# Hyperbolic transformer block with attention, MLP and condition-driven modulation

A Trainium2 kernel in Tile, and a series of changes to it. Each change is traced through the code, then its result is given.

The kernel walks over groups of four 128-row tiles; each group runs `attention(g)` and then `mlp(g, x1)`, with scale, shift and gate rows computed once from `cond` and kept in DRAM tiles. Apart from the constants set up at the start, every instruction is first recorded, alone or with others, as an `Op` in a `Plan`, whose `add` derives dependencies from overlapping regions in the log of each tile, the scratch tags `ja` and `jd` left out. `Plan.run` is a list scheduler: it offers an op when its dependencies have ended in a time model, and starts it when every tile it opens finds a slot under its tag's `bufs`. `issue` emits the ops in that order, and the tile framework adds the semaphores that the order calls for. Matmuls and transposes go to PSUM tags `bank` and `dbl`; ACT, DVE and POOL share the elementwise work, and all transfers are issued from SP.

## The inputs

The reference program's inputs, by name, type and shape:

~~~text
x: float32 [128, 64, 256]
cond_1024: float32 [128, 256]
L0_cond_w_q: float32 [256, 256]
L0_cond_b_q: float32 [256]
L0_cond_w_k: float32 [256, 256]
L0_cond_b_k: float32 [256]
L0_cond_w_v: float32 [256, 256]
L0_cond_b_v: float32 [256]
L0_cond_w_o: float32 [256, 256]
L0_cond_b_o: float32 [256]
L0_cond_w_f1: float32 [256, 1024]
L0_cond_b_f1: float32 [1024]
L0_cond_w_f2: float32 [1024, 256]
L0_cond_b_f2: float32 [256]
L0_cond_w_ada: float32 [256, 1536]
L0_cond_b_ada: float32 [1536]
~~~

## The kernel

This version passes the check below.

~~~python
import heapq
import math
from contextlib import ExitStack
import concourse.bass as bass
import concourse.tile as tile
from concourse import mybir
from concourse.masks import make_identity
from concourse._compat import with_exitstack
F32 = mybir.dt.float32
AF = mybir.ActivationFunctionType
ALU = mybir.AluOpType
AX = mybir.AxisListType
MAXT = 0.9999899864196777
A = math.atanh(MAXT)
EPS = 1e-7
EPS2 = EPS * EPS
LN_EPS = 1e-6
SCL = 2.0**-16
RSCL = 2.0**-8
SMALL = 0.25
TANH_M = 7.90531110763549805**2
TANH_A = [
    -2.76076847742355e-16, 2.00018790482477e-13, -8.60467152213735e-11, 5.12229709037114e-08,
    1.48572235717979e-05, 6.37261928875436e-04, 4.89352455891786e-03,
]
TANH_B = [1.19825839466702e-06, 1.18534705686654e-04, 2.26843463243900e-03, 4.89352518554385e-03]
def _beta(a, b):
    return math.exp(math.lgamma(a) + math.lgamma(b) - math.lgamma(a + b))
class Buf:
    def __init__(self, ap, tag, bufs, space):
        self.ap, self.tag, self.bufs, self.space = ap, tag, bufs, space
        self.psum = space == "psum"
        self.log = []
        self.users = 0
        self.seq = None
class Op:
    __slots__ = ("ways", "eng", "fn", "occ", "key", "deps", "bufs", "n", "start", "end", "nbytes")
class Plan:
    def __init__(self, nc, tc):
        self.nc, self.tc = nc, tc
        self.ops, self.byname, self.tags = [], {}, {}
        self.key = 0
        self.open = None
    def tile(self, pool, shape, tag, name, bufs, dtype=F32, space="sbuf"):
        ap = pool.tile(shape, dtype, tag=tag, name=name, bufs=bufs)
        b = Buf(ap, tag, bufs, space)
        self.byname[ap.tensor.name] = b
        t = self.tags.setdefault(tag, [])
        b.seq = len(t)
        t.append(b)
        return ap
    def region(self, ap):
        b = self.byname.get(ap.tensor.name)
        if b is None:
            return None
        dims = ap.ap
        step = dims[0][0]
        off = int(ap.offset)
        full = b.ap.ap[0][0]
        p0, lo = divmod(off, full)
        hi = lo + 1 + sum(s * (n - 1) for s, n in dims[1:])
        if b.psum:
            lo, hi = lo // 512 * 512, (hi + 511) // 512 * 512
        return b, p0, p0 + dims[0][1], lo, hi
    def add(self, ways, ins, outs, reserve=(), nbytes=0):
        if self.open is not None:
            (eng, fn, occ, lat, _), = ways
            assert eng == self.open[0]
            self.open[1].append(fn)
            self.open[2] += occ
            self.open[3].extend(ins)
            self.open[4].extend(outs)
            self.open[5] = lat
            return
        op = Op()
        op.ways, op.eng, op.key, op.nbytes = ways, ways[0][0], (self.key, len(self.ops)), nbytes
        op.deps, op.bufs, op.n, op.fn = set(), [], len(self.ops), None
        seen = set()
        for ap, write in [(a, False) for a in ins] + [(a, True) for a in outs]:
            r = self.region(ap)
            if r is None:
                continue
            b, p0, p1, lo, hi = r
            if b.tag in ("ja", "jd"):
                continue
            for q0, q1, l, h, w, o in b.log:
                if o is not op and p0 < q1 and q0 < p1 and lo < h and l < hi:
                    if write or w or (b.psum and (len(ways) > 1 or len(o.ways) > 1 or o.eng != op.eng)):
                        op.deps.add(o)
            b.log.append((p0, p1, lo, hi, write, op))
            if id(b) not in seen:
                seen.add(id(b))
                op.bufs.append(b)
        for ap in reserve:
            b = self.byname[ap.tensor.name]
            if id(b) not in seen:
                seen.add(id(b))
                op.bufs.append(b)
        for b in op.bufs:
            b.users += 1
        self.ops.append(op)
    def group(self, eng, reserve=()):
        plan = self
        class G:
            def __enter__(self):
                plan.open = [eng, [], 0.0, [], [], 0.0]
            def __exit__(self, *a):
                e, fns, occ, ins, outs, lat = plan.open
                plan.open = None
                plan.add([(e, lambda: [f() for f in fns], occ, lat, False)], ins, outs, reserve)
        return G()
    def run(self):
        ops = self.ops
        users = {}
        waits = {}
        left = {}
        for o in ops:
            waits[o] = len(o.deps)
            for d in o.deps:
                users.setdefault(d, []).append(o)
        live = {t: 0 for t in self.tags}
        nxt = {t: 0 for t in self.tags}
        started = set()
        for t in self.tags.values():
            for b in t:
                left[b] = b.users
        engines = ["PE", "DVE", "ACT", "POOL", "SP"]
        ready = {e: [] for e in engines}
        free = {e: 0.0 for e in engines}
        held_by = {"DVE": 0.0, "POOL": 0.0}
        events = []
        seq = 0
        def offer(o):
            for w in o.ways:
                heapq.heappush(ready[w[0]], (o.key, o.n, o, w))
        for o in ops:
            if not waits[o]:
                offer(o)
        now, done, dma = 0.0, 0, 0.0
        order = []
        def room(o):
            for b in o.bufs:
                if b in started:
                    continue
                if b.psum or b.tag[0] == "j":
                    if live[b.tag] + sum(1 for c in o.bufs if c.tag == b.tag and c not in started) > b.bufs:
                        return False
                elif nxt[b.tag] != b.seq or live[b.tag] >= b.bufs:
                    return False
            return True
        while done < len(ops):
            progress = False
            for e in engines:
                if free[e] > now + 1e-9:
                    continue
                held, pick = [], None
                h = ready[e]
                other = {"DVE": "POOL", "POOL": "DVE"}.get(e)
                while h:
                    it = heapq.heappop(h)
                    if it[2].fn is not None:
                        continue
                    if not room(it[2]):
                        held.append(it)
                        continue
                    if e == "DVE" and it[3][4] and held_by[other] > now + 0.05:
                        if pick is None:
                            pick = it
                        else:
                            held.append(it)
                        if len(held) < 12:
                            continue
                        break
                    if pick is not None:
                        held.append(pick)
                    pick = it
                    break
                for it in held:
                    heapq.heappush(h, it)
                if pick is None:
                    continue
                o, (o.eng, o.fn, o.occ, lat, lock) = pick[2], pick[3]
                for b in o.bufs:
                    if b not in started:
                        started.add(b)
                        live[b.tag] += 1
                        nxt[b.tag] = max(nxt[b.tag], b.seq + 1)
                o.start = now
                if lock:
                    o.start = max(now, held_by[other])
                    held_by[e] = o.start + o.occ
                free[e] = o.start + o.occ
                if o.nbytes:
                    dma = max(dma, now + 2.2) + o.nbytes / 250e3
                    o.end = dma + 0.3
                else:
                    o.end = free[e] + lat
                order.append(o)
                seq += 1
                heapq.heappush(events, (o.end, seq, 0, o))
                heapq.heappush(events, (free[e], seq, 1, None))
                progress = True
            if progress:
                continue
            if not events:
                stuck = [(o.key, o.eng, [(b.ap.tensor.name, b in started, live[b.tag]) for b in o.bufs]) for e in engines for _, _, o, _ in ready[e][:2]]
                held = {t: [b.ap.tensor.name for b in bs if b in started and left[b]] for t, bs in self.tags.items()}
                held = {t: h for t, h in held.items() if len(h) >= self.tags[t][0].bufs and len(self.tags[t]) > self.tags[t][0].bufs}
                raise RuntimeError(f"no order: {done} of {len(ops)}; {stuck} {held}")
            now = events[0][0]
            while events and events[0][0] <= now + 1e-9:
                _, _, kind, o = heapq.heappop(events)
                if kind:
                    continue
                done += 1
                for u in users.get(o, ()):
                    waits[u] -= 1
                    if not waits[u]:
                        offer(u)
                for b in o.bufs:
                    left[b] -= 1
                    if not left[b]:
                        live[b.tag] -= 1
        self.span = max(o.end for o in ops)
        self.order = order
        return order
    def issue(self):
        with self.tc.manual_schedule():
            for o in self.order:
                o.fn()
    @staticmethod
    def _n(ap):
        n = 1
        for s in ap.shape[1:]:
            n *= s
        return n
    def _ps(self, *aps):
        return any(self.byname[a.tensor.name].psum for a in aps if a.tensor.name in self.byname)
    def _dve(self, fn, n, rate, ins, lock, more=0.0):
        return ("DVE", fn, 0.068 + n / rate + more, 0.115, lock and not self._ps(*ins))
    def _pool(self, fn, occ):
        return ("POOL", fn, occ, 0.11, True)
    def _act_way(self, fn, n, more=0.0):
        return ("ACT", fn, 0.095 + n / 1240.0 + more, 0.13, False)
    def ts(self, out, in0, s1, s2=None, op0=ALU.mult, op1=None, eng="DVE"):
        n = self._n(out)
        ptr = [s for s in (s1, s2) if not isinstance(s, (int, float, type(None)))]
        kw = {} if op1 is None else {"op1": op1}
        ways = []
        for e in eng.split("/"):
            if e == "DVE":
                rate = 960.0 if self._ps(in0, out) else 1330.0
                fn = lambda: self.nc.vector.tensor_scalar(out, in0, s1, s2, op0, **kw)
                ways.append(self._dve(fn, n, rate, [in0, out], True, 0.025 * len(ptr) * (n > 64)))
            elif e == "POOL":
                if op1 is None:
                    fn = lambda: self.nc.gpsimd.tensor_scalar(out, in0, s1, 1.0, op0, ALU.mult)
                else:
                    fn = lambda: self.nc.gpsimd.tensor_scalar(out, in0, s1, s2, op0, op1)
                ways.append(self._pool(fn, 0.16 + n / 700.0))
            else:
                assert op0 == ALU.mult and op1 in (None, ALU.add)
                if op1 is None:
                    fn2 = lambda: self.nc.scalar.activation(out, in0, AF.Copy, scale=s1)
                else:
                    fn2 = lambda: self.nc.scalar.activation(out, in0, AF.Identity, scale=s1, bias=s2)
                ways.append(self._act_way(fn2, n, 0.05 * len(ptr)))
        self.add(ways, [in0] + ptr, [out])
    def tt(self, out, a, b, op, eng="DVE"):
        n = self._n(out)
        ways = []
        for e in eng.split("/"):
            if e == "DVE":
                fn = lambda: self.nc.vector.tensor_tensor(out, a, b, op)
                ways.append(self._dve(fn, n, 960.0, [a, b], True))
            else:
                fn2 = lambda: self.nc.gpsimd.tensor_tensor(out, a, b, op)
                ways.append(self._pool(fn2, 0.1 + n / 465.0))
        self.add(ways, [a, b], [out])
    def stt(self, out, a, s, b, op0, op1, accum=None):
        n = self._n(out)
        ptr = [] if isinstance(s, (int, float)) else [s]
        fn = lambda: self.nc.vector.scalar_tensor_tensor(
            out, a, s, b, op0, op1, **({} if accum is None else {"accum_out": accum})
        )
        more = 0.05 * len(ptr) * (n > 64) + (0.0 if accum is None else 0.07)
        self.add(
            [self._dve(fn, n, 960.0, [a, b], True, more)], [a, b] + ptr, [out] + ([] if accum is None else [accum])
        )
    def recip(self, out, a):
        n = self._n(out)
        self.add([self._dve(lambda: self.nc.vector.reciprocal(out, a), n, 150.0, [a], False)], [a], [out])
    def reduce(self, out, a):
        fn = lambda: self.nc.vector.tensor_reduce(out, a, AX.X, ALU.add)
        self.add([self._dve(fn, self._n(a), 960.0, [a], False)], [a], [out])
    def copy(self, out, a, eng="DVE"):
        n = self._n(out)
        ways = []
        for e in eng.split("/"):
            if e == "DVE":
                rate = 960.0 if self._ps(a) else 1330.0
                ways.append(self._dve(lambda: self.nc.vector.tensor_copy(out, a), n, rate, [a], True))
            else:
                ways.append(self._act_way(lambda: self.nc.scalar.activation(out, a, AF.Copy), n))
        self.add(ways, [a], [out])
    def bn(self, out, a):
        self.add([self._dve(lambda: self.nc.vector.bn_stats(out, a), self._n(a), 960.0, [a], False)], [a], [out])
    def act(self, out, a, func, scale=1.0, bias=None, accum=None):
        n = self._n(out)
        ptr = [s for s in (scale, bias) if s is not None and not isinstance(s, (int, float))]
        kw = {}
        if bias is not None:
            kw["bias"] = bias
        if accum is not None:
            kw["accum_out"] = accum
        fn = lambda: self.nc.scalar.activation(out, a, func, scale=scale, **kw)
        more = 0.04 * len(ptr) + (0.093 if accum is not None else 0.0)
        self.add([self._act_way(fn, n, more)], [a] + ptr, [out] + ([] if accum is None else [accum]))
    def mm(self, out, lhsT, rhs, start, stop):
        n, k = self._n(rhs), lhsT.shape[0]
        occ = 2 * max(n / 1200.0 + 0.002, 0.11) if k == 128 else 0.03
        if k == 128 and self._n(lhsT) == 32:
            occ = 0.25
        fn = lambda: self.nc.tensor.matmul(out, lhsT=lhsT, rhs=rhs, start=start, stop=stop)
        self.add([("PE", fn, occ, 0.2, False)], [lhsT, rhs], [out])
    def tr(self, out, a, ident):
        self.add([("PE", lambda: self.nc.tensor.transpose(out, a, ident), 0.12, 0.2, False)], [a, ident], [out])
    def dmas(self, pairs, nbytes):
        fn = lambda: [self.nc.sync.dma_start(out=o, in_=i) for o, i in pairs]
        self.add([("SP", fn, 0.5 * len(pairs), 0.0, False)], [i for _, i in pairs], [o for o, _ in pairs], nbytes=nbytes)
    def dma(self, out, in_, nbytes, after=None):
        fn = lambda: self.nc.sync.dma_start(out=out, in_=in_)
        self.add([("SP", fn, 0.5, 0.0, False)], [in_], [out], nbytes=nbytes)
        if after is not None:
            self.ops[-1].deps.add(after)
        return self.ops[-1]
@with_exitstack
def kernel_body(
    ctx: ExitStack,
    tc: tile.TileContext,
    x: bass.AP,
    cond: bass.AP,
    w_q: bass.AP,
    b_q: bass.AP,
    w_k: bass.AP,
    b_k: bass.AP,
    w_v: bass.AP,
    b_v: bass.AP,
    w_o: bass.AP,
    b_o: bass.AP,
    w_f1: bass.AP,
    b_f1: bass.AP,
    w_f2: bass.AP,
    b_f2: bass.AP,
    w_ada: bass.AP,
    b_ada: bass.AP,
    out: bass.AP,
):
    nc = tc.nc
    P = 128
    B, S, D = x.shape
    H = 16
    HD = D // H
    FF = w_f1.shape[1]
    NJ = FF // P
    NT = B * S // P
    G = 4
    NG = NT // G
    R = _beta(HD / 2, 0.5) / _beta(D / 2, 0.5)
    assert S == 64 and D == 256 and NT % G == 0 and G % 4 == 0
    assert math.sqrt(H) / R < 1.0
    const = ctx.enter_context(tc.tile_pool(name="const", bufs=1))
    wk = ctx.enter_context(tc.tile_pool(name="wk", bufs=2))
    sm = ctx.enter_context(tc.tile_pool(name="sm", bufs=2))
    dr = ctx.enter_context(tc.tile_pool(name="dr", bufs=1, space=bass.MemoryType.DRAM))
    ps = ctx.enter_context(tc.tile_pool(name="ps", bufs=4, space=bass.MemoryType.PSUM))
    pl = Plan(nc, tc)
    def T(shape, tag, name, bufs=2):
        return pl.tile(wk, shape, tag, name, bufs)
    def C(shape, name):
        return pl.tile(const, shape, name, name, 1)
    def small(shape, tag, bufs=2):
        return pl.tile(sm, shape, tag, tag, bufs)
    def bank(name):
        return pl.tile(ps, [P, 512], "bank", name, 4, space="psum")
    def dbl(name):
        return pl.tile(ps, [P, 1024], "dbl", name, 2, space="psum")
    nc.scalar.preload_act_table_set("natural_log_exp_and_others")
    ident = C([P, P], "ident")
    make_identity(nc, ident)
    ones = C([P, 1], "ones")
    nc.vector.memset(ones, 1.0)
    ones32, mean32 = C([P, 32], "ones32"), C([P, 1], "mean32")
    nc.vector.memset(ones32, 1.0)
    nc.vector.memset(mean32, 1.0 / 32)
    par = C([P, 2], "par")
    nc.vector.tensor_reduce(
        par, ident.rearrange("p (g e s) -> p e g s", e=2, s=HD), AX.XY, ALU.add
    )
    ves = [C([P, 2, H, HD + 1], f"ve{k}") for k in range(2)]
    for v in ves:
        nc.vector.memset(v, R)
    x_t = x.rearrange("(i a) s d -> (a s) i d", a=2)
    out_t = out.rearrange("(i a) s d -> (a s) i d", a=2)
    KB = 1024
    xs = {}
    def load_x(g):
        t = T([P, G, D], "x", f"x{g}", 2)
        for h in range(G // 4):
            i0 = g * G + 4 * h
            pl.dma(t[:, 4 * h : 4 * h + 4, :], x_t[:, i0 : i0 + 4, :], 512 * KB, rows.last if g else None)
        xs[g] = t
    def rsqrt_core(o, ss, tag, room=0):
        shape = list(ss.shape)
        room = [P, max(shape[1], room)] if len(shape) == 2 else shape
        e = small(room, tag + "e", 2)[:, : shape[1]]
        pl.act(e, ss, AF.Ln)
        pl.act(e, e, AF.Exp, scale=-0.5)
        t = small(room, tag + "t", 2)[:, : shape[1]]
        pl.tt(t, e, ss, ALU.mult)
        pl.stt(t, t, -0.5, e, ALU.mult, ALU.mult)
        pl.stt(o, t, 1.5, e, ALU.add, ALU.mult)
    def rsqrt_scaled(ss, tag):
        shape = list(ss.shape)
        m = small(shape, tag + "m", 2)
        pl.ts(m, ss, EPS2, SCL, ALU.max, ALU.mult)
        o = small(shape, tag + "o", 2)
        rsqrt_core(o, m, tag)
        return o
    def clip_factor(o, ss, tag):
        r = rsqrt_scaled(ss, tag)
        pl.ts(o, r, A * RSCL, 1.0, ALU.mult, ALU.min)
    def norm_scalars(st, tag, n, s, o, vv, room=0):
        def sc(k, bufs=1):
            return small([P, max(n, room)], tag + k, bufs)[:, :n]
        sm_, df, sv = sc("sm"), sc("df"), sc("sv")
        pl.tt(sm_, st[:, :, 1], st[:, :, 4], ALU.add)
        pl.tt(df, st[:, :, 1], st[:, :, 4], ALU.subtract)
        pl.tt(sv, st[:, :, 2], st[:, :, 5], ALU.add)
        s2 = sc("s2")
        pl.tt(s2, sm_, sm_, ALU.mult)
        pl.tt(df, df, df, ALU.mult)
        pl.stt(sv, df, D / 4.0, sv, ALU.mult, ALU.add)
        pl.stt(vv, s2, D / 4.0, sv, ALU.mult, ALU.add)
        m, rn = sc("m"), sc("rn")
        pl.ts(m, vv, EPS2, SCL, ALU.max, ALU.mult)
        rsqrt_core(rn, m, tag + "rn", room)
        nn, l1, l2, c, mm_, z = sc("nn"), sc("l1"), sc("l2"), sc("c"), sc("mm"), sc("z")
        pl.stt(nn, m, RSCL / SCL, rn, ALU.mult, ALU.mult)
        pl.ts(mm_, m, 1.0 / SCL, SMALL * SMALL, ALU.mult, ALU.min)
        pl.ts(nn, nn, MAXT, None, ALU.min)
        pl.ts(z, mm_, 1.0 / 11, None, ALU.mult)
        pl.act(l1, nn, AF.Ln, scale=1.0, bias=ones)
        pl.act(l2, nn, AF.Ln, scale=-1.0, bias=ones)
        for k in range(4, 0, -1):
            pl.stt(z, z, 1.0 / (2 * k + 1), mm_, ALU.add, ALU.mult)
        pl.tt(l1, l1, l2, ALU.subtract)
        pl.stt(l1, l1, 0.5 * RSCL, rn, ALU.mult, ALU.mult)
        pl.stt(z, z, 1.0, l1, ALU.add, ALU.subtract)
        pl.stt(z, nn, SMALL, z, ALU.is_lt, ALU.mult)
        pl.tt(c, z, l1, ALU.add)
        q, rq = sc("q"), sc("rq")
        pl.tt(q, c, c, ALU.mult)
        pl.stt(q, q, 1.0 / D, sv, ALU.mult, ALU.mult)
        pl.ts(q, q, LN_EPS, None, ALU.add)
        rsqrt_core(rq, q, tag + "rq", room)
        pl.tt(s, c, rq, ALU.mult)
        pl.stt(o, sm_, -0.5, s, ALU.mult, ALU.mult)
    def mobius_scalars(x2, wp, xpd, tag):
        def sc(k, bufs=1):
            return small([P, G], tag + k, bufs)
        p2 = wp[:, 1, :]
        r = rsqrt_scaled(wp, tag + "r")
        f, m = sc("f"), sc("m")
        pl.ts(f, r[:, 0, :], A * RSCL, 1.0, ALU.mult, ALU.min)
        pl.tt(m, f, f, ALU.mult)
        pl.tt(m, m, p2, ALU.mult)
        pl.ts(m, m, TANH_M, None, ALU.min)
        a_, b_ = TANH_A, TANH_B
        k, d = sc("k"), sc("d")
        pl.stt(k, m, a_[1] / a_[0], m, ALU.add, ALU.mult)
        pl.stt(d, m, b_[1] / b_[0], m, ALU.add, ALU.mult)
        for c in a_[2:6]:
            pl.stt(k, k, c / a_[0], m, ALU.add, ALU.mult)
        pl.stt(d, d, b_[2] / b_[0], m, ALU.add, ALU.mult)
        pl.ts(d, d, b_[3] / b_[0], b_[0] / a_[0], ALU.add, ALU.mult)
        rd = sc("rd")
        pl.recip(rd, d)
        pl.stt(k, k, a_[6] / a_[0], rd, ALU.add, ALU.mult)
        pl.tt(k, k, f, ALU.mult)
        pl.stt(k, r[:, 1, :], RSCL, k, ALU.mult, ALU.min)
        y2, xy = sc("y2"), sc("xy")
        pl.tt(y2, k, k, ALU.mult)
        pl.tt(y2, y2, p2, ALU.mult)
        pl.tt(xy, k, xpd, ALU.mult)
        t1, den = sc("t1"), sc("den")
        pl.stt(t1, xy, 2.0, y2, ALU.mult, ALU.add)
        pl.tt(den, x2, y2, ALU.mult)
        pl.stt(den, xy, 2.0, den, ALU.mult, ALU.add)
        pl.ts(den, den, 1.0, EPS, ALU.add, ALU.max)
        rq = sc("rq")
        pl.recip(rq, den)
        a, b = sc("a", 2), sc("b", 2)
        pl.stt(a, t1, 1.0, rq, ALU.add, ALU.mult)
        pl.stt(b, x2, 1.0, k, ALU.subtract, ALU.mult)
        pl.stt(b, b, -1.0, rq, ALU.mult, ALU.mult)
        return a, b
    cond_sb = T([P, D], "z", "cond_sb", 1)
    pl.dma(cond_sb, cond, 128 * KB)
    wada, bada, ada, behind = [], [], [], []
    for n, w in ((0, 512), (1, 1024)):
        wada.append([T([P, w], "yTm" if n else "hT", f"wada{n}{c}", 2 if n else NJ + 1) for c in range(2)])
    for n in range(3):
        bada.append(T([P, 512], "hT", f"bada{n}", NJ + 1))
        ada.append(T([P, 512], "hT", f"ada{n}", NJ + 1))
    for c in range(2):
        pl.dma(wada[0][c], w_ada[c * P : (c + 1) * P, 0:512], 256 * KB)
    load_x(0)
    pl.dma(bada[0], b_ada[0:512].partition_broadcast(P), 256 * KB)
    wqkv = C([P, 2, 3 * D], "wqkv")
    bqkv = C([P, 3 * D], "bqkv")
    wo = C([P, 2, D], "wo")
    bo = C([P, D], "bo")
    w1 = C([P, 2, FF], "w1")
    b1 = C([P, NJ], "b1")
    w2 = C([P, NJ, D], "w2")
    b2 = C([P, D], "b2")
    cols = [slice(k * D, (k + 1) * D) for k in range(3)]
    pl.dmas([(wqkv[:, :, c], w.rearrange("(c p) f -> p c f", p=P)) for c, w in zip(cols, (w_q, w_k, w_v))], 768 * KB)
    pl.dmas([(bqkv[:, c], b.partition_broadcast(P)) for c, b in zip(cols, (b_q, b_k, b_v))], 384 * KB)
    for c in range(2):
        behind.append(pl.dma(wada[1][c], w_ada[c * P : (c + 1) * P, 512 : 6 * D], 512 * KB))
    for n in (1, 2):
        behind.append(pl.dma(bada[n], b_ada[n * 512 : (n + 1) * 512].partition_broadcast(P), 256 * KB))
    condT = T([P, 2, B], "kT", "condT", 1)
    cps = bank("cps")
    with pl.group("PE"):
        for c in range(2):
            pl.tr(cps[:, c * B : (c + 1) * B], cond_sb[:, c * P : (c + 1) * P], ident)
    pl.copy(condT.rearrange("p c b -> p (c b)"), cps[:, : 2 * B])
    parts = {}
    for k0, nk in ((0, 2), (2, 1), (3, 2), (5, 1)):
        parts[k0] = pl.tile(dr, [B, nk * D], f"ada_d{k0}", f"ada_d{k0}", 1)
    for n in range(3):
        aps = bank(f"aps{n}")
        with pl.group("PE"):
            for c in range(2):
                w = wada[0][c] if n == 0 else wada[1][c][:, (n - 1) * 512 : n * 512]
                pl.mm(aps, condT[:, c, :], w, c == 0, c == 1)
        for h in range(2):
            k = 2 * n + h
            part = slice(h * D, (h + 1) * D)
            one = 1.0 if k in (1, 4) else 0.0
            pl.stt(ada[n][:, part], aps[:, part], one, bada[n][:, part], ALU.add, ALU.add)
            if k in (1, 2, 4, 5):
                k0 = k - 1 if k in (1, 4) else k
                lo = max(0, k0 - 2 * n) * D
                if k in (1, 2, 5):
                    wrote = pl.dma(parts[k0], ada[n][:, lo : (h + 1) * D], (k - k0 + 1) * 128 * KB)
                else:
                    pl.dma(parts[3][:, 0:D], ada[1][:, D : 2 * D], 128 * KB)
                    pl.dma(parts[3][:, D : 2 * D], ada[2][:, 0:D], 128 * KB)
    def load_rest():
        pl.dma(wo, w_o.rearrange("(c p) f -> p c f", p=P), 256 * KB, wrote)
        pl.dma(bo, b_o.partition_broadcast(P), 128 * KB, wrote)
        pl.dma(w1, w_f1.rearrange("(c p) f -> p c f", p=P), 1024 * KB, wrote)
        pl.dma(b1, b_f1.rearrange("(j p) -> p j", p=P), 4 * KB, wrote)
        pl.dma(w2, w_f2.rearrange("(j p) f -> p j f", p=P), 1024 * KB, wrote)
        pl.dma(b2, b_f2.partition_broadcast(P), 128 * KB, wrote)
    def rows(dst, i0, n, k0, nk):
        for a in range(2):
            part = parts[k0]
            src = bass.AP(part.tensor, part.offset + (2 * i0 + a) * nk * D, [[0, S], [2 * nk * D, n], [1, nk * D]])
            op = pl.dma(dst[a * S : (a + 1) * S], src, S * n * nk * D * 4)
            if i0 == 2 and a == 1 and rows.last is None:
                rows.last = op
                for o in behind:
                    o.deps.add(op)
    rows.last = None
    def modulated(src, l0, i0, s, o, k0, tag):
        y = T([P, 4, D], "y" + tag[0], f"y{tag}", 1)
        nss = small([P, 4], "nss" + tag[0])
        for t in range(4):
            pl.ts(y[:, t, :], src[:, l0 + t, :], s[:, t : t + 1], o[:, t : t + 1], ALU.mult, ALU.add, eng="ACT/DVE")
        for h in range(2):
            hs_ = slice(2 * h, 2 * h + 2)
            md = T([P, 2, 2 * D], "md" + tag[0], f"md{tag}{h}", 2)
            rows(md, i0 + 2 * h, 2, k0, 2)
            pl.tt(y[:, hs_, :], y[:, hs_, :], md[:, :, D : 2 * D], ALU.mult)
            pl.tt(y[:, hs_, :], y[:, hs_, :], md[:, :, 0:D], ALU.add, eng="DVE/POOL" if i0 < G else "POOL")
        for t in range(4):
            j = T([P, D], "ja", f"jy{tag}{t}", 1)
            pl.act(j, y[:, t, :], AF.Square, accum=nss[:, t : t + 1])
        f = small([P, 4], "fy" + tag[0])
        clip_factor(f, nss, "cf" + tag[0])
        return y, f
    def transposed(y, tag):
        yT = T([P, 2, 512], "yT" + tag[0], f"yT{tag}", 2)
        tp = dbl(f"tp{tag}")
        with pl.group("PE", [yT]):
            for c in range(2):
                for t in range(4):
                    pl.tr(tp[:, c * 512 + t * P : c * 512 + (t + 1) * P], y[:, t, c * P : (c + 1) * P], ident)
        pl.act(yT.rearrange("p c s -> p (c s)"), tp, AF.Copy)
        return yT
    def gated(w, gt, p, x_row, w2c, p2c, xpc, tag):
        pl.tt(p, w, gt, ALU.mult)
        for t in range(2):
            j1 = T([P, D], "ja", f"j1{tag}{t}", 1)
            pl.act(j1, w[:, t, :], AF.Square, accum=w2c[:, t : t + 1])
            j2 = T([P, D], "ja", f"j2{tag}{t}", 1)
            pl.act(j2, p[:, t, :], AF.Square, accum=p2c[:, t : t + 1])
            j3 = T([P, D], "jd", f"j3{tag}{t}", 1)
            pl.stt(j3, x_row[:, t, :], 1.0, p[:, t, :], ALU.mult, ALU.mult, accum=xpc[:, t : t + 1])
    def attention_pair(l, i0, t0, yT, fy, x_g, x1, wp, xpd):
        tag = f"a{i0}"
        u = T([P, 2, 3 * D], "u", f"u{tag}", 2)
        for t in range(2):
            qk = dbl(f"qkv{tag}{t}")
            cols = slice((t0 + t) * P, (t0 + t + 1) * P)
            with pl.group("PE", [u]):
                for n0, n1_ in ((0, 512), (512, 768)):
                    for c in range(2):
                        pl.mm(qk[:, n0:n1_], yT[:, c, cols], wqkv[:, c, n0:n1_], c == 0, c == 1)
            pl.stt(u[:, t, :], qk[:, 0 : 3 * D], fy[:, t0 + t : t0 + t + 1], bqkv, ALU.mult, ALU.add)
        hs = small([P, 6, H + 1], "hs")
        for t in range(2):
            usq = T([P, 3, D], "usq", f"usq{tag}{t}", 1)
            pl.act(usq.rearrange("p a d -> p (a d)"), u[:, t, :], AF.Square)
            pl.reduce(hs[:, 3 * t : 3 * t + 3, 0:H], usq.rearrange("p a (h e) -> p a h e", e=HD))
        pl.reduce(hs[:, :, H : H + 1], hs[:, :, 0:H])
        r = rsqrt_scaled(hs.rearrange("p a h -> p (a h)"), "rh").rearrange("p (a h) -> p a h", h=H + 1)
        lim = small([P, 6, 1], "lim")
        pl.ts(lim, r[:, :, H : H + 1], R * A * RSCL, R, ALU.mult, ALU.min)
        g = small([P, 6, H], "g")
        pl.stt(g, r[:, :, 0:H], A * RSCL, lim.to_broadcast([P, 6, H]), ALU.mult, ALU.min)
        ve = ves[(i0 // 2) % 2]
        for t in range(2):
            uq = u[:, t, 0:512].rearrange("p (a e) -> p a e", e=HD)
            gq = g[:, 3 * t : 3 * t + 2, :].rearrange("p a h -> p (a h)")
            pl.tt(uq, uq, gq.unsqueeze(2).to_broadcast([P, 2 * H, HD]), ALU.mult, eng="POOL")
        for t in range(2):
            pl.tt(
                ve[:, t, :, 0:HD], u[:, t, 512:768].rearrange("p (h e) -> p h e", e=HD),
                g[:, 3 * t + 2, :].unsqueeze(2).to_broadcast([P, H, HD]), ALU.mult,
            )
        kT = T([P, 2, 2, P], "kT", f"kT{tag}", 1)
        qx = T([P, 2, 2, 2, P], "qx", f"qx{tag}", 1)
        tq = dbl(f"tq{tag}")
        tq5 = tq.rearrange("p (a t f s) -> p a t f s", a=2, t=2, f=2)
        with pl.group("PE", [kT, qx]):
            for a in range(2):
                for t in range(2):
                    for f in range(2):
                        c0 = a * 256 + f * P
                        pl.tr(tq5[:, a, t, f, :], u[:, t, c0 : c0 + P], ident)
        for e in range(2):
            pl.act(
                qx.rearrange("p t f e s -> p (t f) e s")[:, :, e, :],
                tq5[:, 0].rearrange("p t f s -> p (t f) s"), AF.Copy, scale=par[:, e : e + 1],
            )
        pl.copy(kT.rearrange("p t f s -> p (t f s)"), tq[:, 512:1024], eng="DVE/ACT")
        pt = T([P, 4, 2, 2, 2, S], "pt", f"pt{tag}", 1)
        sc = [dbl(f"sc{tag}{k}").rearrange("p (r t f n) -> p r t f n", r=2, t=2, f=2) for k in range(2)]
        with pl.group("PE", [pt]):
            for t in range(2):
                for f in range(2):
                    for b in range(2):
                        for rg in range(4):
                            rows_ = slice(32 * rg, 32 * rg + 32)
                            toks = slice(S * b, S * b + S)
                            pl.mm(sc[rg // 2][toks, rg % 2, t, f], kT[rows_, t, f, toks], qx[rows_, t, f, :, toks], True, True)
        for k in range(2):
            pl.act(
                pt[:, 2 * k : 2 * k + 2].rearrange("p r t f e s -> p (r t f e s)"),
                sc[k].rearrange("p r t f n -> p (r t f n)"), AF.Exp, scale=1.0 / math.sqrt(HD),
            )
        z = T([P, 2, 2, 8, HD], "z", f"z{tag}", 1)
        av = dbl(f"av{tag}")
        avh = av.rearrange("p (b x) -> p b x", b=2)[:, :, : 16 * (HD + 1)].rearrange("p b (t h e) -> p b t h e", t=2, h=8)
        with pl.group("PE", [z]):
            for t in range(2):
                for h in range(8):
                    rg, e = h // 2, h % 2
                    for f in range(2):
                        for b in range(2):
                            toks = slice(S * b, S * b + S)
                            f_ = f ^ b
                            pl.mm(
                                avh[S * f_ : S * f_ + S, b, t, h, :], pt[toks, rg, t, f_, e, :], ve[toks, t, 8 * f_ + h, :],
                                True, True,
                            )
        rd = small([P, 2, 2, 8, 1], "rd")
        for b in range(2):
            pl.recip(rd[:, b], avh[:, b, :, :, HD : HD + 1])
            pl.tt(z[:, :, b], avh[:, b, :, :, 0:HD], rd[:, b].to_broadcast([P, 2, 8, HD]), ALU.mult)
        zT = T([P, 2, 2, 2, S], "zT", f"zT{tag}", 1)
        tz = bank(f"tz{tag}").rearrange("p (x f s) -> p x f s", x=4, f=2)
        zf = z.rearrange("p t b h d -> p (t b) (h d)")
        with pl.group("PE", [zT]):
            for k in range(4):
                pl.tr(tz[:, k].rearrange("p f s -> p (f s)"), zf[:, k, :], ident)
        for f in range(2):
            pl.copy(zT[:, f].rearrange("p t b s -> p (t b) s"), tz[:, :, f, :], eng="ACT/DVE")
        zTf = zT.rearrange("p c t b s -> p c (t b s)")
        w = T([P, 2, D], "w", f"w{tag}", 2)
        gt = T([P, 2, D], "ga", f"ga{tag}", 2)
        rows(gt, i0, 2, 2, 1)
        wps = bank(f"wp{tag}")
        with pl.group("PE", [w]):
            for t in range(2):
                for c in range(2):
                    pl.mm(wps[:, t * D : (t + 1) * D], zTf[:, c, t * P : (t + 1) * P], wo[:, c, :], c == 0, c == 1)
        pl.tt(w, wps.rearrange("p (t d) -> p t d", t=2), bo.unsqueeze(1).to_broadcast([P, 2, D]), ALU.add)
        gated(
            w, gt, x1[:, l : l + 2, :], x_g[:, l : l + 2, :], wp[:, 0, l : l + 2], wp[:, 1, l : l + 2],
            xpd[:, l : l + 2], tag,
        )
    def attention(g):
        x_g = xs[g]
        s, o, x2 = (t[:, g * G : (g + 1) * G] for t in (s_all, o_all, x2_all))
        x1 = T([P, G, D], "x1", f"x1_{g}", 3)
        wp, xpd = small([P, 2, G], "wpa"), small([P, G], "xpa")
        for qd in range(G // 4):
            i0 = g * G + 4 * qd
            tag = f"a{i0}"
            y, fy = modulated(x_g, 4 * qd, i0, s[:, 4 * qd : 4 * qd + 4], o[:, 4 * qd : 4 * qd + 4], 0, tag)
            yT = transposed(y, tag)
            for pr in range(2):
                attention_pair(4 * qd + 2 * pr, i0 + 2 * pr, 2 * pr, yT, fy, x_g, x1, wp, xpd)
        a, b = mobius_scalars(x2, wp, xpd, "ma")
        for i in range(G):
            ax = T([P, D], "jx", f"ax{g}_{i}", 2)
            pl.ts(ax, x_g[:, i, :], a[:, i : i + 1], None, ALU.mult, eng="ACT/POOL")
            pl.stt(x1[:, i, :], x1[:, i, :], b[:, i : i + 1], ax, ALU.mult, ALU.add)
        return x1
    def mlp(g, x1):
        st = small([P, G, 6], "n2st")
        for i in range(G):
            pl.bn(st[:, i, :], x1[:, i, :])
        s, o, x2 = small([P, G], "n2s"), small([P, G], "n2o"), small([P, G], "n2vv", 3)
        norm_scalars(st, "n2", G, s, o, x2)
        p2 = T([P, G, D], "p2", f"p2_{g}", 2)
        wp, xpd = small([P, 2, G], "wpm"), small([P, G], "xpm")
        for qd in range(G // 4):
            l0 = 4 * qd
            i0 = g * G + l0
            tag = f"m{i0}"
            y, fy = modulated(x1, l0, i0, s[:, l0 : l0 + 4], o[:, l0 : l0 + 4], 3, tag)
            for t in range(4):
                pl.ts(y[:, t, :], y[:, t, :], fy[:, t : t + 1], None, ALU.mult, eng="ACT/DVE")
            yT = transposed(y, tag)
            hT = []
            hsum = bank(f"hsum{tag}")
            hq = []
            for j in range(NJ):
                hj = T([P, 512], "hT", f"hT{tag}{j}", NJ + 1)
                hp = bank(f"hp{tag}{j}")
                with pl.group("PE", [hj]):
                    for c in range(2):
                        pl.mm(hp, w1[:, c, j * P : (j + 1) * P], yT[:, c, :], c == 0, c == 1)
                pl.act(hj, hp, AF.Identity, bias=b1[:, j : j + 1])
                hT.append(hj)
                q = T([P, 512], "hq", f"hq{tag}{j}", 5)
                pl.act(q, hj, AF.Square)
                hq.append(q)
                if j % 4 == 3:
                    with pl.group("PE"):
                        for k in range(4):
                            pl.mm(hsum[32 * k : 32 * k + 32, :], ones32, hq[j - 3 + k], j == 3, j == NJ - 1)
            hacc = T([P, 512], "hacc", f"hacc{tag}", 1)
            pl.copy(hacc, hsum, eng="DVE/ACT")
            hn = bank(f"hn{tag}")
            with pl.group("PE"):
                for t in range(4):
                    pl.mm(hn[:, t : t + 1], hacc[:, t * P : (t + 1) * P], mean32, True, True)
            fh = small([P, 4], "fh")
            clip_factor(fh, hn[:, 0:4], "ch")
            for k in range(2):
                f = T([P, 2, D], "f", f"f{tag}{k}", 2)
                gt = T([P, 2, D], "gm", f"gm{tag}{k}", 2)
                rows(gt, i0 + 2 * k, 2, 5, 1)
                fp = bank(f"fp{tag}{k}")
                for t in range(2):
                    tt_ = 2 * k + t
                    with pl.group("PE", [f]):
                        for j in range(NJ):
                            pl.mm(fp[:, t * D : (t + 1) * D], hT[j][:, tt_ * P : (tt_ + 1) * P], w2[:, j, :], j == 0, j == NJ - 1)
                for t in range(2):
                    tt_ = 2 * k + t
                    pl.stt(f[:, t, :], fp[:, t * D : (t + 1) * D], fh[:, tt_ : tt_ + 1], b2, ALU.mult, ALU.add)
                l = l0 + 2 * k
                gated(
                    f, gt, p2[:, l : l + 2, :], x1[:, l : l + 2, :], wp[:, 0, l : l + 2], wp[:, 1, l : l + 2],
                    xpd[:, l : l + 2], f"{tag}{k}",
                )
        a, b = mobius_scalars(x2, wp, xpd, "mm")
        for i in range(G):
            if i % 2 == 0:
                xr = T([P, 2, D], "xr", f"xr{g}_{i}", 2)
                pl.dma(xr, x_t[:, g * G + i : g * G + i + 2, :], 256 * KB, rows.last)
            bx = T([P, D], "jx", f"bx{g}_{i}", 2)
            pl.stt(bx, x1[:, i, :], a[:, i : i + 1], xr[:, i % 2, :], ALU.mult, ALU.add)
            pl.stt(p2[:, i, :], p2[:, i, :], b[:, i : i + 1], bx, ALU.mult, ALU.add)
            if i % 4 == 3:
                i0 = g * G + i - 3
                pl.dma(out_t[:, i0 : i0 + 4, :], p2[:, i - 3 : i + 1, :], 512 * KB)
    s_all, o_all, x2_all = C([P, NT], "s_all"), C([P, NT], "o_all"), C([P, NT], "x2_all")
    BATCH = 6 * G
    def statistics(i0, i1, tile_of):
        st = small([P, BATCH, 6], "n1st", 1)[:, : i1 - i0, :]
        for i in range(i0, i1):
            pl.bn(st[:, i - i0, :], tile_of(i))
        norm_scalars(st, "n1", i1 - i0, *(t[:, i0:i1] for t in (s_all, o_all, x2_all)), BATCH)
    def passing(i):
        if i % 2 == 0:
            t = passing.t = T([P, 2, D], "xp", f"xp{i}", 2)
            pl.dma(t, x_t[:, i : i + 2, :], 256 * KB, rows.last)
        return passing.t[:, i % 2, :]
    LAG = 3
    batches = {0: (1, 2), 1: (2, 5), 3: (5, 10), 8: (10, 16)}
    for g in range(NG):
        pl.key = g
        if g == 0:
            statistics(0, G, lambda i: xs[0][:, i, :])
            load_rest()
        else:
            load_x(g)
        x1 = attention(g)
        if g in batches:
            pl.key = g + 0.5
            statistics(batches[g][0] * G, batches[g][1] * G, passing)
        pl.key = g + LAG
        mlp(g, x1)
    pl.run()
    pl.issue()
    kernel_body.plan = pl
_INS = ["x", "cond_1024"] + [
    "L0_cond_" + n
    for n in (
        "w_q b_q w_k b_k w_v b_v w_o b_o w_f1 b_f1 w_f2 b_f2 w_ada b_ada".split()
    )
]
def kernel(**inputs):
    import numpy as _np
    import concourse.bacc as _bacc
    import concourse.tile as _tile
    from concourse import mybir as _mybir
    from concourse.bass_utils import run_bass_kernel_spmd as _run
    nc = _bacc.Bacc("TRN2", target_bir_lowering=False, num_devices=1)
    arrays, args = {}, []
    for name in _INS:
        a = _np.ascontiguousarray(inputs[name])
        arrays[f"in_{name}_dram"] = a
        args.append(
            nc.dram_tensor(
                f"in_{name}_dram", a.shape, _mybir.dt.from_np(a.dtype), kind="ExternalInput"
            ).ap()
        )
    shape = tuple(inputs["x"].shape)
    args.append(nc.dram_tensor("out_0_dram", shape, _mybir.dt.float32, kind="ExternalOutput").ap())
    with _tile.TileContext(nc) as tc:
        kernel_body(tc, *args)
    r = _run(nc, [arrays], core_ids=[0])
    return r.results[0]["out_0_dram"]
~~~

## The check

Each version is built for the chip and then run in the instruction-level simulator with its race detector on. The run must end, and the outputs must be finite and agree with the reference within bounds. A version can fail by a data race (a PSUM bank conflict among them), a semaphore race, a deadlock, NaN or inf, wrong values, a read of memory that it has not written, or a refusal by the build. The simulator fills memory that was never written with NaN and refuses most reads of bytes that still belong to an earlier tile. Tile gives a tile its slot at its first write; tiles of one tag take their slots in the order in which the code first writes them, while other ready work may be reordered; a deadlock over slots is found when the kernel is built.

## Change 1, to the kernel above

~~~diff
--- before.py
+++ after.py
@@ -507,12 +507,11 @@
         return a, b
     cond_sb = T([P, D], "z", "cond_sb", 1)
     pl.dma(cond_sb, cond, 128 * KB)
-    wada, bada, ada, behind = [], [], [], []
+    wada, bada, behind = [], [], []
     for n, w in ((0, 512), (1, 1024)):
         wada.append([T([P, w], "yTm" if n else "hT", f"wada{n}{c}", 2 if n else NJ + 1) for c in range(2)])
     for n in range(3):
         bada.append(T([P, 512], "hT", f"bada{n}", NJ + 1))
-        ada.append(T([P, 512], "hT", f"ada{n}", NJ + 1))
     for c in range(2):
         pl.dma(wada[0][c], w_ada[c * P : (c + 1) * P, 0:512], 256 * KB)
     load_x(0)
@@ -525,9 +524,9 @@
     b1 = C([P, NJ], "b1")
     w2 = C([P, NJ, D], "w2")
     b2 = C([P, D], "b2")
-    cols = [slice(k * D, (k + 1) * D) for k in range(3)]
-    pl.dmas([(wqkv[:, :, c], w.rearrange("(c p) f -> p c f", p=P)) for c, w in zip(cols, (w_q, w_k, w_v))], 768 * KB)
-    pl.dmas([(bqkv[:, c], b.partition_broadcast(P)) for c, b in zip(cols, (b_q, b_k, b_v))], 384 * KB)
+    for k, (w, b) in enumerate(((w_q, b_q), (w_k, b_k), (w_v, b_v))):
+        pl.dma(wqkv[:, :, k * D : (k + 1) * D], w.rearrange("(c p) f -> p c f", p=P), 256 * KB)
+        pl.dma(bqkv[:, k * D : (k + 1) * D], b.partition_broadcast(P), 128 * KB)
     for c in range(2):
         behind.append(pl.dma(wada[1][c], w_ada[c * P : (c + 1) * P, 512 : 6 * D], 512 * KB))
     for n in (1, 2):
@@ -538,6 +537,7 @@
         for c in range(2):
             pl.tr(cps[:, c * B : (c + 1) * B], cond_sb[:, c * P : (c + 1) * P], ident)
     pl.copy(condT.rearrange("p c b -> p (c b)"), cps[:, : 2 * B])
+    ada = T([P, 6 * D], "pt", "ada", 1)
     parts = {}
     for k0, nk in ((0, 2), (2, 1), (3, 2), (5, 1)):
         parts[k0] = pl.tile(dr, [B, nk * D], f"ada_d{k0}", f"ada_d{k0}", 1)
@@ -551,22 +551,18 @@
             k = 2 * n + h
             part = slice(h * D, (h + 1) * D)
             one = 1.0 if k in (1, 4) else 0.0
-            pl.stt(ada[n][:, part], aps[:, part], one, bada[n][:, part], ALU.add, ALU.add)
+            pl.stt(ada[:, k * D : (k + 1) * D], aps[:, part], one, bada[n][:, part], ALU.add, ALU.add)
             if k in (1, 2, 4, 5):
                 k0 = k - 1 if k in (1, 4) else k
-                lo = max(0, k0 - 2 * n) * D
-                if k in (1, 2, 5):
-                    wrote = pl.dma(parts[k0], ada[n][:, lo : (h + 1) * D], (k - k0 + 1) * 128 * KB)
-                else:
-                    pl.dma(parts[3][:, 0:D], ada[1][:, D : 2 * D], 128 * KB)
-                    pl.dma(parts[3][:, D : 2 * D], ada[2][:, 0:D], 128 * KB)
+                part = parts[k0]
+                pl.dma(part, ada[:, k0 * D : (k + 1) * D], (k - k0 + 1) * 128 * KB)
     def load_rest():
-        pl.dma(wo, w_o.rearrange("(c p) f -> p c f", p=P), 256 * KB, wrote)
-        pl.dma(bo, b_o.partition_broadcast(P), 128 * KB, wrote)
-        pl.dma(w1, w_f1.rearrange("(c p) f -> p c f", p=P), 1024 * KB, wrote)
-        pl.dma(b1, b_f1.rearrange("(j p) -> p j", p=P), 4 * KB, wrote)
-        pl.dma(w2, w_f2.rearrange("(j p) f -> p j f", p=P), 1024 * KB, wrote)
-        pl.dma(b2, b_f2.partition_broadcast(P), 128 * KB, wrote)
+        pl.dma(wo, w_o.rearrange("(c p) f -> p c f", p=P), 256 * KB, rows.last)
+        pl.dma(bo, b_o.partition_broadcast(P), 128 * KB, rows.last)
+        pl.dma(w1, w_f1.rearrange("(c p) f -> p c f", p=P), 1024 * KB, rows.last)
+        pl.dma(b1, b_f1.rearrange("(j p) -> p j", p=P), 4 * KB, rows.last)
+        pl.dma(w2, w_f2.rearrange("(j p) f -> p j f", p=P), 1024 * KB, rows.last)
+        pl.dma(b2, b_f2.partition_broadcast(P), 128 * KB, rows.last)
     def rows(dst, i0, n, k0, nk):
         for a in range(2):
             part = parts[k0]
@@ -587,7 +583,7 @@
             md = T([P, 2, 2 * D], "md" + tag[0], f"md{tag}{h}", 2)
             rows(md, i0 + 2 * h, 2, k0, 2)
             pl.tt(y[:, hs_, :], y[:, hs_, :], md[:, :, D : 2 * D], ALU.mult)
-            pl.tt(y[:, hs_, :], y[:, hs_, :], md[:, :, 0:D], ALU.add, eng="DVE/POOL" if i0 < G else "POOL")
+            pl.tt(y[:, hs_, :], y[:, hs_, :], md[:, :, 0:D], ALU.add, eng="POOL")
         for t in range(4):
             j = T([P, D], "ja", f"jy{tag}{t}", 1)
             pl.act(j, y[:, t, :], AF.Square, accum=nss[:, t : t + 1])
@@ -823,10 +819,11 @@
         pl.key = g
         if g == 0:
             statistics(0, G, lambda i: xs[0][:, i, :])
-            load_rest()
         else:
             load_x(g)
         x1 = attention(g)
+        if g == 0:
+            load_rest()
         if g in batches:
             pl.key = g + 0.5
             statistics(batches[g][0] * G, batches[g][1] * G, passing)
~~~

The change gathers the three `ada` tiles into one under tag `pt`, splits the `wqkv` and `bqkv` loads, puts one add on POOL only, and moves `load_rest()` after `attention(0)`, its DMAs ordered after `rows.last`. Two things are to be checked: whether `ada` gives up its only `pt` slot before `attention_pair` needs it, and whether `wo` and `bo` are written before `attention(0)` reads them.

`ada` holds 6 × 256 columns and is tile 0 of tag `pt`, which has one slot; `pta0` is tile 1. Its users are six `stt` writes and four `dma` reads. Those with `k >= 2` need `wada[1]`, `bada[1]` and `bada[2]`, held in `behind` until `rows.last`. That copy needs only `parts[0]`, made from columns 0 to 511 of `ada`, and an `md` slot. All ten users end, and the slot passes to the group that reserves `pt`.

`attention(0)` calls `attention_pair` twice, and each call records a PE group with `wo[:, c, :]` as `rhs`. The log of `wo` holds no write then, so neither group gets an edge for it. `load_rest()` comes afterwards: `pl.dma(wo, ...)` is a write, finds both groups in the log, and `if write or w` makes the load wait for them. Both groups are emitted ahead of the load, and `wps` is summed from `wo` bytes not yet written. `bo` has the same fault, but its read in `pl.tt(w, ...)` needs `wps`, so `wo` is met first.

Verdict: it reads memory that it has not written, or goes out of bounds.

Result: the version read memory that it had not written, or went out of bounds.

~~~text
RuntimeError: Attempt to read data for sbuf tensor wo_98 (id: 24) accessed memory that's uninitialized
~~~

## Change 2, to the kernel above

~~~diff
--- before.py
+++ after.py
@@ -823,10 +823,11 @@
         pl.key = g
         if g == 0:
             statistics(0, G, lambda i: xs[0][:, i, :])
-            load_rest()
         else:
             load_x(g)
         x1 = attention(g)
+        if g == 0:
+            load_rest()
         if g in batches:
             pl.key = g + 0.5
             statistics(batches[g][0] * G, batches[g][1] * G, passing)
~~~

The change moves the call of `load_rest()` in the first group from before `attention(g)` to after it, leaving the DMAs themselves as they were. Two things are to be checked: whether the DMAs into `wo` and `bo` are ordered before the reads that `attention_pair` records in the first group, and whether `w1`, `b1`, `w2` and `b2` are written before `mlp` reads them.

`attention(0)` calls `attention_pair` twice. Each call records a PE group with `wo[:, c, :]` as `rhs` and a `pl.tt(w, ...)` that reads `bo`. `add` takes its edges from `b.log`, which holds only ops recorded earlier, and `load_rest()` is now called after both pairs. The logs of `wo` and `bo` hold no write at these reads, so the reads get no edge to a load.

When `pl.dma(wo, ...)` is recorded, it is a write and the log holds two reading groups. `if write or w` adds both to its `deps`, beside `wrote`. `run` offers it after all of them have ended, so both groups stand in `order` before the load.

`w1`, `b1`, `w2` and `b2` are first read in `mlp(0)`, recorded below the call, so those reads do find the writes in the log and wait. The break is at `wo`: the first `wps` group multiplies by bytes that no transfer has filled. `bo` is a second fault, met later because its `tt` also reads `wps`.

Verdict: it reads memory that it has not written, or goes out of bounds.

Result: the version read memory that it had not written, or went out of bounds.

~~~text
RuntimeError: Attempt to read data for sbuf tensor wo_101 (id: 27) accessed memory that's uninitialized
~~~

## Change 3, to the kernel above

~~~diff
--- before.py
+++ after.py
@@ -525,9 +525,9 @@
     b1 = C([P, NJ], "b1")
     w2 = C([P, NJ, D], "w2")
     b2 = C([P, D], "b2")
-    cols = [slice(k * D, (k + 1) * D) for k in range(3)]
-    pl.dmas([(wqkv[:, :, c], w.rearrange("(c p) f -> p c f", p=P)) for c, w in zip(cols, (w_q, w_k, w_v))], 768 * KB)
-    pl.dmas([(bqkv[:, c], b.partition_broadcast(P)) for c, b in zip(cols, (b_q, b_k, b_v))], 384 * KB)
+    for k, (w, b) in enumerate(((w_q, b_q), (w_k, b_k), (w_v, b_v))):
+        pl.dma(wqkv[:, :, k * D : (k + 1) * D], w.rearrange("(c p) f -> p c f", p=P), 256 * KB)
+        pl.dma(bqkv[:, k * D : (k + 1) * D], b.partition_broadcast(P), 128 * KB)
     for c in range(2):
         behind.append(pl.dma(wada[1][c], w_ada[c * P : (c + 1) * P, 512 : 6 * D], 512 * KB))
     for n in (1, 2):
~~~

The change replaces the two grouped `dmas` calls for `wqkv` and `bqkv` with six separate `dma` calls, alternating weight and bias for q, k and v. Two things are to be checked: whether the six transfers fill every column of `wqkv` and `bqkv` before `attention_pair` reads them, and whether the dependencies that `region` yields for the strided `wqkv` slices leave an order that ends.

`wqkv` has two chunks of 768 elements per partition. Each slice `wqkv[:, :, k * D : (k + 1) * D]` fills 256 columns of both chunks, so k = 0, 1, 2 fill all 1536; the three `bqkv` slices fill its 768. For the weight loads `region` yields the spans [0, 1024), [256, 1280) and [512, 1536). The PE group in `attention_pair` reads [0, 512), [768, 1280), [512, 768) and [1280, 1536). Recorded as one op, it overlaps all three spans and waits for all three loads. The `stt` reads `bqkv` whole and waits for the three bias loads.

The spans overlap although the bytes do not, so the load for k waits for that of q, and the load for v for both. These edges point from a later op to an earlier one. The edges that point forward are those of `behind` on `rows.last`, a copy from `parts[0]`, which rests on `condT`, `wada[0]` and `bada[0]`. None of these waits for `wqkv`, so no circle arises and the order ends.

Verdict: it passes the check.

Result: the version passed the check.
